# A change to a kernel

A Trainium2 kernel in raw Bass for eight cores. Each change is traced through the code before it is run; then its result is given, and at the end why.

## The inputs

From the reference program:

~~~python
kernel_name = 'mk_rec_standalone_d1_rec_r8_43b0fc'
~~~

The reference program's inputs, by name, type and shape, before any split over the cores:

~~~text
r_dense: float32 [2048, 13]
r_sparse_idx: int32 [2048, 26]
L0_rec_bias: float32 [1, 1]
L0_rec_emb_tables: float32 [26, 12500, 64]
L0_rec_lin_tables: float32 [26, 12500]
L0_rec_Wd: float32 [13, 64]
L0_rec_Wld: float32 [13, 1]
L0_rec_bld: float32 [1]
L0_rec_W1: float32 [1728, 1024]
L0_rec_W2: float32 [1024, 512]
L0_rec_W3: float32 [512, 256]
L0_rec_Wout: float32 [256, 1]
~~~

## The kernel

This version passes the check below.

~~~python
from contextlib import ExitStack
import concourse.bass as bass
from concourse import mybir
F32 = mybir.dt.float32
F32R = mybir.dt.float32r
I32 = mybir.dt.int32
BF16 = mybir.dt.bfloat16
ALU = mybir.AluOpType
ACT = mybir.ActivationFunctionType
AX = mybir.AxisListType
P = 128
CORES = 8
BATCH, FEATURES, VOCAB, DIM, ND = 2048 // CORES, 26, 12500, 64, 13
H1, H2, H3 = 1024, 512, 256
TILES = BATCH // P
ROW = DIM + 1
AUG = ND + 2
FPC = P // DIM
CHUNKS = FEATURES // FPC
PAIR = FPC * ROW
EMB = slice(1, 1 + P)
STEPS = TILES * CHUNKS
BANK = 512
HALVES = H1 // BANK
K2, K3 = H1 // P, H2 // P
PIECE = 2 * P
Q1, Q2 = H1 // PIECE, H2 // PIECE
XRING = 4
STAGES = 4
EARLY = 2
AHEAD = 4
S_SPACED, FILL = 2, 600
DEEP, PLACES = 2, 4
BLOCKS = [(0, 4), (4, 8), (8, 12), (12, 13)]
NB = len(BLOCKS)
PARTS = NB + 1
UNITS = CHUNKS + 1
DENSE_UNIT = 6
UNIT_OF = [c if c < DENSE_UNIT else c + 1 for c in range(CHUNKS)]
W1_PARTS = [(0, 1), (1, 2), (2, 4), (4, 6), (6, 8), (8, 10), (10, 12), (12, 14), (14, 16), (16, 18)]
PART_OF = [next(j for j, (u0, u1) in enumerate(W1_PARTS) if u0 <= u < u1) for u in range(UNITS + 4)]
DENSE_WITH = {8: 0, CHUNKS + 3: 1}
KPU = H1 // H2
ALL_UNITS = UNITS + K2 // KPU
W3_BEHIND = 18
SQUARES_WITH = {CHUNKS + 1: (0, 1), CHUNKS + 2: (2, 3)}
S_HIDDEN1 = CHUNKS
S_LAYER2 = CHUNKS + 1
S_FM = CHUNKS + 2
S_RELU2 = S_LAYER2 + K2
S_LAYER3 = S_RELU2 + 1
FM_SUM, FM_Y = 2, 4
def deepfm(nc, table, idx, dense_t, dense_w, w1, w2, w3, out):
    with ExitStack() as ctx:
        def sb(name, shape, dt):
            return ctx.enter_context(nc.sbuf_tensor(name, shape, dt))
        def sem(name):
            return ctx.enter_context(nc.semaphore(name))
        w1_hi, w1_lo = sb("w1_hi", [P, UNITS, H1], F32R), sb("w1_lo", [P, UNITS, H1], F32R)
        stage = sb("stage", [P, STAGES, H1], F32)
        w2_hi, w2_lo = sb("w2_hi", [P, K2, H2], F32R), sb("w2_lo", [P, K2, H2], F32R)
        w3_all = sb("w3_all", [P, (K3 + 1) * H3], F32)
        w3_sb = w3_all[:, 0:K3 * H3].rearrange("p (k n) -> p k n", n=H3)
        wo = w3_all[:, K3 * H3:]
        raw_idx = sb("raw_idx", [P, TILES, FEATURES], I32)
        feature = sb("feature", [P, TILES, FEATURES], I32)
        table_of = sb("table_of", [P, TILES, FEATURES], F32)
        held_idx = sb("held_idx", [P, TILES, FEATURES], F32)
        rows = sb("rows", [P, TILES, FEATURES], I32)
        emb = sb("emb", [P, TILES, CHUNKS, PAIR], F32)
        ident = sb("ident", [P, P], F32)
        fill = sb("fill", [P, FILL], F32)
        dense = sb("dense", [AUG, BATCH], F32)
        dw = sb("dw", [AUG, P + 1], F32)
        xd = sb("xd", [P, BATCH], F32R)
        x_hi, x_lo = sb("x_hi", [P, XRING, P], F32R), sb("x_lo", [P, XRING, P], F32R)
        hidden1 = sb("hidden1", [P, H1], F32)
        hidden2, products = hidden1[:, 0:H2], hidden1[:, H2:H2 + H3]
        h1_hi, h1_lo = sb("h1_hi", [P, K2, P], F32R), sb("h1_lo", [P, K2, P], F32R)
        h2_t = sb("h2_t", [P, K3, P], F32)
        junk = sb("junk", [P, BANK], BF16)
        part = sb("part", [P, PARTS + 1, PAIR], F32)
        sum_pair = sb("sum_pair", [P, PAIR], F32)
        sum_e = sb("sum_e", [P, DIM], F32)
        linear = sb("linear", [P, TILES], F32)
        sq_parts = sb("sq_parts", [P, TILES, PARTS], F32)
        sq = sb("sq", [P, TILES], F32)
        sum_sq = sb("sum_sq", [P, TILES], F32)
        shallow = sb("shallow", [P, TILES], F32)
        deep = sb("deep", [P, TILES], F32)
        y = sb("y", [P, TILES], F32)
        acc1 = ctx.enter_context(nc.psum_tensor("acc1", [P, TILES, HALVES, BANK], F32))
        late = ctx.enter_context(nc.psum_tensor("late", [P, 2, BANK], F32))
        acc2, acc3 = late[:, 0, :], late[:, 1, :]
        tp = ctx.enter_context(nc.psum_tensor("tp", [P, 2, BANK], F32))
        tpd = tp[:, 1, :]
        s_idx, s_dense = sem("idx_landed"), sem("dense_landed")
        s_w3 = sem("w3_landed")
        s_w1 = [sem(f"w1_landed{j}") for j in range(len(W1_PARTS))]
        s_feature, s_ident, s_zero = sem("feature_numbered"), sem("ident_ready"), sem("part_zeroed")
        s_fill = sem("scratch_filled")
        s_calc, s_rows = sem("rows_chain"), sem("rows_ready")
        s_chunk = [sem(f"chunk_landed{s}") for s in range(STEPS)]
        s_demb, s_xdhi, s_xdlo, s_dpart = (sem("dense_embedded"), sem("xd_hi_ready"), sem("xd_lo_ready"),
                                           sem("dense_sums_copied"))
        s_t, s_xhi, s_xlo, s_xused = sem("transposed"), sem("x_hi_ready"), sem("x_lo_ready"), sem("x_used")
        s_whp, s_whi, s_wlo = sem("w1_hi_in_psum"), sem("w_hi_ready"), sem("w_lo_ready")
        s_sq, s_sums, s_fm = sem("squares_done"), sem("block_sums"), sem("fm_chain")
        s_l1, s_r1a, s_r1v = sem("l1_done"), sem("relu1_act"), sem("relu1_dve")
        s_t1, s_h1hi, s_h1lo = sem("h1_transposed"), sem("h1_hi_ready"), sem("h1_lo_ready")
        s_l2, s_r2a, s_r2v = sem("l2_done"), sem("relu2_act"), sem("relu2_dve")
        s_t2, s_h2a, s_h2v = sem("h2_transposed"), sem("h2_copied_act"), sem("h2_copied_dve")
        s_shallow = sem("shallow_chain")
        s_l3, s_deep, s_y, s_out = sem("l3_done"), sem("deep_ready"), sem("y_ready"), sem("out_landed")
        def xt(s):
            at = s // 2 % (PLACES // 2) * P
            return tp[:, s % 2, at:at + P]
        def piece1_t(t, q):
            if t == 0:
                return acc1[:, 0, q // 2, (q % 2) * PIECE:(q % 2 + 1) * PIECE]
            return tp[:, q, 0:PIECE] if q < 2 else acc1[:, 0, q - 2, 0:PIECE]
        def piece2_t(t, r):
            return acc1[:, 0, r, 0:PIECE] if t == 0 else tp[:, r, 0:PIECE]
        def acc2_half(t, r):
            if t == 0:
                return acc2[:, r * PIECE:(r + 1) * PIECE]
            return (acc2 if r == 0 else acc3)[:, 0:PIECE]
        def acc3_of(t):
            return acc3[:, 0:H3] if t == 0 else acc1[:, 1, 0, 0:H3]
        def unit_parts(u):
            if u < UNITS:
                return w1_hi[:, u, :], w1_lo[:, u, :]
            k = (u - UNITS) * KPU
            return tuple(w[:, k:k + KPU, :].rearrange("p k n -> p (k n)") for w in (w2_hi, w2_lo))
        def rounded(u):
            banks = acc1[:, 1, :, :] if u % 2 == 0 else late[:, :, :]
            return banks.rearrange("p h n -> p (h n)")
        def square_count(t, b):
            return TILES + (NB + 1) * t + b + 1
        def step_done(s):
            t, c = divmod(s, CHUNKS)
            if c == CHUNKS - 1:
                return s_l1, HALVES * (t + 1)
            return s_xused, s - t + 1
        block = ctx.enter_context(nc.Block())
        @block.sync
        def _(sp):
            sp.dma_start(raw_idx[:, :, :], idx.rearrange("(p t) f -> p t f", t=TILES)).then_inc(s_idx, 16)
            for j, (u0, u1) in enumerate(W1_PARTS):
                if u1 > STAGES:
                    sp.wait_ge(s_whi, u1 - STAGES)
                    sp.wait_ge(s_wlo, u1 - STAGES)
                at = u0 % STAGES
                w, first = (w1, 0) if u0 < UNITS else (w2, UNITS)
                sp.dma_start(stage[:, at:at + u1 - u0, :], w[:, (u0 - first) * H1:(u1 - first) * H1].rearrange(
                    "p (u n) -> p u n", n=H1)).then_inc(s_w1[j], 16)
            sp.wait_ge(s_t, W3_BEHIND)
            sp.dma_start(w3_all[:, :], w3).then_inc(s_w3, 16)
            sp.wait_ge(s_y, TILES)
            sp.dma_start(out.rearrange("(p t) o -> p (t o)", t=TILES), y[:, :]).then_inc(s_out, 16)
            sp.wait_ge(s_out, 16)
        @block.gpsimd
        def _(pool):
            pool.iota(feature[:, :, :], pattern=[[0, TILES], [1, FEATURES]], base=0,
                      channel_multiplier=0).then_inc(s_feature, 1)
            pool.memset(ident[:, :], 0.0).then_inc(s_ident, 1)
            pool.wait_ge(s_ident, 1)
            pool.affine_select(out=ident[:, :], in_=ident[:, :], compare_op=ALU.not_equal, fill=1.0, base=0,
                               pattern=[[-1, P]], channel_multiplier=1).then_inc(s_ident, 1)
            pool.wait_ge(s_rows, 1)
            for s in range(STEPS):
                t, c = divmod(s, CHUNKS)
                if s >= AHEAD:
                    pool.wait_ge(s_t, s - AHEAD + 1)
                if s >= S_SPACED:
                    if s > S_SPACED:
                        pool.wait_ge(s_fill, s - S_SPACED)
                    pool.memset(fill[:, :], 0.0).then_inc(s_fill, 1)
                for f in range(FPC):
                    row = rows[:, t, FPC * c + f:FPC * c + f + 1]
                    pool.indirect_dma_start(
                        out=emb[:, t, c, f * ROW:(f + 1) * ROW], out_offset=None, in_=table[:, :],
                        in_offset=bass.IndirectOffsetOnAxis(ap=row, axis=0)).then_inc(s_chunk[s], 16)
        @block.scalar
        def _(act):
            act.dma_start(dw[:, :], dense_w).then_inc(s_dense, 16)
            act.dma_start(dense[:, :], dense_t).then_inc(s_dense, 16)
            def square(before, x, total):
                if before > 0:
                    act.wait_ge(s_sq, before)
                shape = junk[:, 0:x.free_size()]
                if len(x.shape) == 3:
                    shape = shape.rearrange("p (c d) -> p c d", d=x.shape[2])
                nc.scalar.activation(shape, x, ACT.Square, accum_out=total).then_inc(s_sq, 1)
            def dense_squares():
                act.wait_ge(s_dpart, 1)
                for t in range(TILES):
                    square(t, part[:, t * PARTS, ROW:ROW + DIM], sq_parts[:, t, NB:NB + 1])
            def x_step(s):
                act.wait_ge(s_t, s + 1)
                if s >= XRING:
                    act.wait_ge(*step_done(s - XRING))
                nc.scalar.activation(x_hi[:, s % XRING, :], xt(s), ACT.Copy).then_inc(s_xhi, 1)
            def split_weights(u):
                act.wait_ge(s_w1[PART_OF[u]], 16)
                if u >= 2:
                    act.wait_ge(s_wlo, u - 1)
                if u < UNITS:
                    nc.scalar.activation(rounded(u).bitcast(F32R), stage[:, u % STAGES, :],
                                         ACT.Copy).then_inc(s_whp, 1)
                nc.scalar.activation(unit_parts(u)[0], stage[:, u % STAGES, :], ACT.Copy).then_inc(s_whi, 1)
            def block_squares(t, b):
                c0, c1 = BLOCKS[b]
                for cc in range(c0, c1):
                    act.wait_ge(s_chunk[t * CHUNKS + cc], 16 * FPC)
                square(square_count(t, b) - 1, emb[:, t, c0:c1, EMB], sq_parts[:, t, b:b + 1])
            def relu1(t):
                act.wait_ge(s_l1, HALVES * t + 1)
                for q in range(Q1 // 2):
                    nc.scalar.activation(hidden1[:, q * PIECE:(q + 1) * PIECE],
                                         acc1[:, t, 0, q * PIECE:(q + 1) * PIECE], ACT.Relu).then_inc(s_r1a, 1)
            def split1(t):
                for q in range(Q1):
                    act.wait_ge(s_t1, Q1 * t + (q // 2 * 2 + 2 if t == 0 else q + 1))
                    nc.scalar.activation(h1_hi[:, 2 * q:2 * q + 2, :],
                                         piece1_t(t, q).rearrange("p (k n) -> p k n", n=P),
                                         ACT.Copy).then_inc(s_h1hi, 1)
            def relu2(t):
                act.wait_ge(s_l2, 1 if t == 0 else 2)
                nc.scalar.activation(hidden2[:, 0:PIECE], acc2_half(t, 0), ACT.Relu).then_inc(s_r2a, 1)
            def copy2(t):
                act.wait_ge(s_t2, Q2 * t + 1)
                nc.scalar.activation(h2_t[:, 0:2, :], piece2_t(t, 0).rearrange("p (k n) -> p k n", n=P),
                                     ACT.Copy).then_inc(s_h2a, 1)
            def sum_squares(t):
                act.wait_ge(s_fm, FM_SUM * t + 2)
                square(square_count(t, NB) - 1, sum_e[:, :], sum_sq[:, t:t + 1])
            act.wait_ge(s_demb, 1)
            nc.scalar.activation(xd[:, :], tpd[:, 0:BATCH], ACT.Copy).then_inc(s_xdhi, 1)
            split_weights(0)
            dense_squares()
            for u in range(1, EARLY):
                split_weights(u)
            for s in range(STEPS):
                x_step(s)
                if s == S_HIDDEN1 + 1:
                    relu1(0)
                    split1(0)
                if s == S_RELU2 + 1:
                    relu2(0)
                if s == S_RELU2 + 2:
                    copy2(0)
                if s + EARLY < ALL_UNITS:
                    split_weights(s + EARLY)
                for b in SQUARES_WITH.get(s, ()):
                    block_squares(0, b)
                for b, (c0, c1) in enumerate(BLOCKS):
                    if s == CHUNKS + c1 - 1:
                        block_squares(1, b)
                if s == S_FM:
                    sum_squares(0)
            relu1(1)
            split1(1)
            sum_squares(1)
            relu2(1)
            copy2(1)
        @block.vector
        def _(dve):
            def number_rows():
                nc.vector.scalar_tensor_tensor(table_of[:, :, :], raw_idx[:, :, :], 0.0, feature[:, :, :],
                                               ALU.is_lt, ALU.add).then_inc(s_calc, 1)
                nc.vector.tensor_scalar(held_idx[:, :, :], raw_idx[:, :, :], float(VOCAB - 1), float(-VOCAB), ALU.min,
                                        ALU.max).then_inc(s_calc, 1)
                dve.wait_ge(s_calc, 2)
                nc.vector.scalar_tensor_tensor(rows[:, :, :], table_of[:, :, :], float(VOCAB), held_idx[:, :, :],
                                               ALU.mult, ALU.add).then_inc(s_rows, 1)
            def rest(lo, whole, hi):
                return nc.vector.tensor_tensor(lo, whole, hi, ALU.subtract)
            def split_weights(u):
                hi, lo = unit_parts(u)
                if u < UNITS:
                    dve.wait_ge(s_whp, u + 1)
                else:
                    dve.wait_ge(s_whi, u + 1)
                rest(lo, stage[:, u % STAGES, :], rounded(u) if u < UNITS else hi.bitcast(F32)).then_inc(s_wlo, 1)
            def x_step(s):
                dve.wait_ge(s_xhi, s + 1)
                rest(x_lo[:, s % XRING, :], xt(s),
                     x_hi[:, s % XRING, :].bitcast(F32)).then_inc(s_xlo, 1)
            def block_sums(s):
                t, c = divmod(s, CHUNKS)
                for b, (c0, c1) in enumerate(BLOCKS):
                    if c == c1 - 1:
                        for cc in range(c0, c1):
                            dve.wait_ge(s_chunk[t * CHUNKS + cc], 16 * FPC)
                        if t > 0:
                            dve.wait_ge(s_fm, FM_SUM * t)
                        nc.vector.tensor_reduce(part[:, 1 + b, :], emb[:, t, c0:c1, :].rearrange("p c d -> p d c"),
                                                AX.X, ALU.add).then_inc(s_sums, 1)
            def relu1(t):
                dve.wait_ge(s_l1, HALVES * t + 2)
                for q in range(Q1 // 2, Q1):
                    at = (q - Q1 // 2) * PIECE
                    nc.vector.tensor_scalar_max(hidden1[:, q * PIECE:(q + 1) * PIECE],
                                                acc1[:, t, 1, at:at + PIECE], 0.0).then_inc(s_r1v, 1)
            def split1(t):
                for q in range(Q1):
                    dve.wait_ge(s_h1hi, Q1 * t + (q // 2 * 2 + 2 if t == 0 else q + 1))
                    rest(h1_lo[:, 2 * q:2 * q + 2, :], piece1_t(t, q).rearrange("p (k n) -> p k n", n=P),
                         h1_hi[:, 2 * q:2 * q + 2, :].bitcast(F32)).then_inc(s_h1lo, 1)
            def relu2(t):
                if t == 0:
                    dve.wait_ge(s_r2a, 1)
                else:
                    dve.wait_ge(s_l2, 3)
                nc.vector.tensor_scalar_max(hidden2[:, PIECE:2 * PIECE], acc2_half(t, 1), 0.0).then_inc(s_r2v, 1)
            def copy2(t):
                dve.wait_ge(s_t2, Q2 * t + 2)
                nc.vector.tensor_copy(h2_t[:, 2:4, :],
                                      piece2_t(t, 1).rearrange("p (k n) -> p k n", n=P)).then_inc(s_h2v, 1)
            def fm_sums(t):
                dve.wait_ge(s_sums, NB * (t + 1))
                dve.wait_ge(s_zero, 1)
                if t > 0:
                    dve.wait_ge(s_shallow, FM_Y * t)
                nc.vector.tensor_reduce(sum_pair[:, :], part[:, t:t + PARTS, :].rearrange("p n d -> p d n"),
                                        AX.X, ALU.add).then_inc(s_fm, 1)
                dve.wait_ge(s_fm, FM_SUM * t + 1)
                if t > 0:
                    dve.wait_ge(s_sq, square_count(0, NB))
                nc.vector.tensor_tensor(sum_e[:, :], sum_pair[:, 1:1 + DIM], sum_pair[:, ROW:ROW + DIM],
                                        ALU.add).then_inc(s_fm, 1)
            def fm_out(t):
                at = slice(t, t + 1)
                dve.wait_ge(s_sq, square_count(t, NB))
                nc.vector.tensor_reduce(sq[:, at], sq_parts[:, t, :], AX.X, ALU.add).then_inc(s_shallow, 1)
                nc.vector.tensor_tensor(linear[:, at], sum_pair[:, 0:1], sum_pair[:, PAIR - 1:PAIR],
                                        ALU.add).then_inc(s_shallow, 1)
                dve.wait_ge(s_shallow, FM_Y * t + 2)
                nc.vector.tensor_tensor(sq[:, at], sum_sq[:, at], sq[:, at], ALU.subtract).then_inc(s_shallow, 1)
                dve.wait_ge(s_shallow, FM_Y * t + 3)
                nc.vector.scalar_tensor_tensor(shallow[:, at], sq[:, at], 0.5, linear[:, at], ALU.mult,
                                               ALU.add).then_inc(s_shallow, 1)
            def layer4(t):
                dve.wait_ge(s_l3, t + 1)
                if t == 0:
                    dve.wait_ge(s_w3, 16)
                else:
                    dve.wait_ge(s_deep, t)
                nc.vector.scalar_tensor_tensor(products[:, :], acc3_of(t), 0.0, wo[:, :], ALU.max, ALU.mult,
                                               accum_out=deep[:, t:t + 1]).then_inc(s_deep, 1)
                dve.wait_ge(s_deep, t + 1)
                dve.wait_ge(s_shallow, FM_Y * (t + 1))
                nc.vector.tensor_tensor(y[:, t:t + 1], deep[:, t:t + 1], shallow[:, t:t + 1],
                                        ALU.add).then_inc(s_y, 1)
            nc.vector.memset(part[:, 0:PARTS + 1:PARTS, 0:ROW], 0.0).then_inc(s_zero, 1)
            dve.wait_ge(s_feature, 1)
            dve.wait_ge(s_idx, 16)
            number_rows()
            dve.wait_ge(s_xdhi, 1)
            lower = xd[DIM:P, :]
            rest(lower, tpd[DIM:P, 0:BATCH], lower.bitcast(F32)).then_inc(s_xdlo, 1)
            nc.vector.tensor_copy(
                part[:, 0:PARTS + 1:PARTS, ROW:PAIR],
                tpd[:, BATCH:BATCH + TILES * ROW].rearrange("p (t d) -> p t d", d=ROW)).then_inc(s_dpart, 1)
            for u in range(EARLY):
                split_weights(u)
            for s in range(STEPS):
                x_step(s)
                if s == S_HIDDEN1 + 1:
                    relu1(0)
                    split1(0)
                if s == S_RELU2 + 1:
                    relu2(0)
                if s == S_RELU2 + 2:
                    copy2(0)
                if s + EARLY < ALL_UNITS:
                    split_weights(s + EARLY)
                if s == S_LAYER3 + 2:
                    layer4(0)
                block_sums(s)
                if s == S_FM - 1:
                    fm_sums(0)
                if s == S_FM + 2:
                    fm_out(0)
            relu1(1)
            split1(1)
            fm_sums(1)
            fm_out(1)
            relu2(1)
            copy2(1)
            layer4(1)
        @block.tensor
        def _(pe):
            def embed_dense():
                pe.wait_ge(s_dense, 32)
                nc.tensor.matmul(tpd[:, 0:BATCH], dw[:, 0:P], dense[:, :], start=True, stop=True)
                for t in range(TILES):
                    at = BATCH + t * ROW
                    last = nc.tensor.matmul(tpd[:, at:at + ROW], dense[:, t * P:(t + 1) * P], dw[:, DIM:P + 1],
                                            start=True, stop=True)
                last.then_inc(s_demb, 1)
            def dense_products(t):
                if t == 0:
                    pe.wait_ge(s_xdlo, 1)
                    pe.wait_ge(s_whi, DENSE_UNIT + 1)
                    pe.wait_ge(s_wlo, DENSE_UNIT + 1)
                for w in (w1_hi, w1_lo):
                    for half in range(HALVES):
                        nc.tensor.matmul(acc1[:, t, half, :], xd[:, t * P:(t + 1) * P],
                                         w[:, DENSE_UNIT, half * BANK:(half + 1) * BANK], start=False, stop=False,
                                         skip_group_check=True)
            def transpose_chunk(s):
                t, c = divmod(s, CHUNKS)
                pe.wait_ge(s_chunk[s], 16 * FPC)
                if s == 1:
                    pe.wait_ge(s_xdlo, 1)
                    pe.wait_ge(s_dpart, 1)
                if s >= PLACES:
                    pe.wait_ge(s_xlo, s - PLACES + 1)
                nc.tensor.transpose(xt(s), emb[:, t, c, EMB], ident[:, :]).then_inc(s_t, 1)
            def chunk_product(s, x, w, half, start=False, stop=False):
                t, c = divmod(s, CHUNKS)
                return nc.tensor.matmul(acc1[:, t, half, :], x[:, s % XRING, :],
                                        w[:, UNIT_OF[c], half * BANK:(half + 1) * BANK],
                                        start=start, stop=stop, skip_group_check=True)
            def step(s):
                for half in range(HALVES):
                    chunk_product(s, x_hi, w1_hi, half, start=s % CHUNKS == 0)
                if s == 0:
                    transpose_chunk(1)
                if s < CHUNKS:
                    pe.wait_ge(s_wlo, UNIT_OF[s] + 1)
                for half in range(HALVES):
                    chunk_product(s, x_hi, w1_lo, half)
                pe.wait_ge(s_xlo, s + 1)
                for half in range(HALVES):
                    last = chunk_product(s, x_lo, w1_hi, half)
                last.then_inc(s_xused, 1)
                beside(s)
                if s + DEEP < STEPS:
                    transpose_chunk(s + DEEP)
            def last_step(s):
                if s < CHUNKS:
                    pe.wait_ge(s_wlo, UNIT_OF[s] + 1)
                for half in range(HALVES):
                    for w in (w1_hi, w1_lo):
                        chunk_product(s, x_hi, w, half)
                    if half == 0:
                        pe.wait_ge(s_xlo, s + 1)
                    chunk_product(s, x_lo, w1_hi, half, stop=True).then_inc(s_l1, 1)
                if s + DEEP < STEPS:
                    transpose_chunk(s + DEEP)
            def transpose1(t, q):
                if t == 0:
                    pe.wait_ge(s_r1a, Q1 // 2)
                    pe.wait_ge(s_r1v, Q1 // 2)
                elif q < Q1 // 2:
                    pe.wait_ge(s_r1a, Q1 // 2 * t + q + 1)
                else:
                    pe.wait_ge(s_r1v, Q1 // 2 * t + q - Q1 // 2 + 1)
                    pe.wait_ge(s_h2a, 1)
                    pe.wait_ge(s_h2v, 1)
                for k in range(2):
                    at = q * PIECE + k * P
                    last = nc.tensor.transpose(piece1_t(t, q)[:, k * P:(k + 1) * P], hidden1[:, at:at + P],
                                               ident[:, :])
                last.then_inc(s_t1, 1)
            def layer2_products(t, k, at, cols):
                pe.wait_ge(s_h1hi, Q1 * t + k // 2 + 1)
                if t == 0:
                    pe.wait_ge(s_wlo, UNITS + k // KPU + 1)
                for w in (w2_hi, w2_lo):
                    nc.tensor.matmul(at, h1_hi[:, k, :], w[:, k, cols], start=k == 0 and w is w2_hi, stop=False,
                                     skip_group_check=True)
                pe.wait_ge(s_h1lo, Q1 * t + k // 2 + 1)
                last = nc.tensor.matmul(at, h1_lo[:, k, :], w2_hi[:, k, cols], start=False, stop=k == K2 - 1,
                                        skip_group_check=True)
                if k == K2 - 1:
                    last.then_inc(s_l2, 1)
            def layer2_first(k):
                layer2_products(0, k, acc2[:, :], slice(0, H2))
            def layer2_second(r):
                for k in range(K2):
                    layer2_products(1, k, acc2_half(1, r), slice(r * PIECE, (r + 1) * PIECE))
            def transpose2(t, r):
                if r == 0:
                    pe.wait_ge(s_r2a, t + 1)
                else:
                    pe.wait_ge(s_r2v, t + 1)
                for k in range(2):
                    at = r * PIECE + k * P
                    last = nc.tensor.transpose(piece2_t(t, r)[:, k * P:(k + 1) * P], hidden2[:, at:at + P],
                                               ident[:, :])
                last.then_inc(s_t2, 1)
            def layer3(t, r):
                if r == 0:
                    pe.wait_ge(s_h2a, t + 1)
                else:
                    pe.wait_ge(s_h2v, t + 1)
                if t == 0 and r == 0:
                    pe.wait_ge(s_w3, 16)
                for k in (2 * r, 2 * r + 1):
                    last = nc.tensor.matmul(acc3_of(t), h2_t[:, k, :], w3_sb[:, k, :], start=k == 0,
                                            stop=k == K3 - 1)
                if r == Q2 - 1:
                    last.then_inc(s_l3, 1)
            def beside(s):
                if s == S_HIDDEN1:
                    for q in range(Q1):
                        transpose1(0, q)
                if S_LAYER2 <= s < S_LAYER2 + K2:
                    layer2_first(s - S_LAYER2)
                if s == S_RELU2:
                    for r in range(Q2):
                        transpose2(0, r)
                if s == S_LAYER3:
                    for r in range(Q2):
                        layer3(0, r)
            embed_dense()
            pe.wait_ge(s_ident, 2)
            transpose_chunk(0)
            for s in range(STEPS):
                pe.wait_ge(s_xhi, s + 1)
                if s < CHUNKS:
                    pe.wait_ge(s_whi, UNIT_OF[s] + 1)
                if s % CHUNKS == CHUNKS - 1:
                    last_step(s)
                else:
                    step(s)
                if s in DENSE_WITH:
                    dense_products(DENSE_WITH[s])
            for q in range(Q1):
                transpose1(1, q)
            pe.wait_ge(s_deep, 1)
            layer2_second(0)
            layer2_second(1)
            transpose2(1, 0)
            transpose2(1, 1)
            layer3(1, 0)
            layer3(1, 1)
def kernel(**inputs):
    import numpy as np
    import concourse.bacc as bacc
    from concourse.bass_utils import run_bass_kernel_spmd as run
    a = {k: np.asarray(v) for k, v in inputs.items()}
    emb, lin = a["L0_rec_emb_tables"], a["L0_rec_lin_tables"]
    table = np.empty((FEATURES, VOCAB, ROW), np.float32)
    table[0::2, :, 0], table[0::2, :, 1:] = lin[0::2], emb[0::2]
    table[1::2, :, :DIM], table[1::2, :, DIM] = emb[1::2], lin[1::2]
    table = table.reshape(-1, ROW)
    ones = np.ones((CORES * BATCH, AUG - ND), np.float32)
    x = np.concatenate([a["r_dense"], ones], axis=1).reshape(CORES, P, TILES, AUG)
    dense_t = x.transpose(0, 3, 2, 1).reshape(CORES, AUG, BATCH)
    dense_w = np.zeros((AUG, 2 * DIM + 1), np.float32)
    dense_w[:ND, 0:DIM] = a["L0_rec_Wd"]
    dense_w[:ND, DIM:2 * DIM] = a["L0_rec_Wd"]
    dense_w[:ND, 2 * DIM:] = a["L0_rec_Wld"]
    dense_w[ND, 2 * DIM] = a["L0_rec_bld"][0]
    dense_w[ND + 1, 2 * DIM] = a["L0_rec_bias"][0, 0]
    idx = a["r_sparse_idx"].reshape(CORES, BATCH, FEATURES)
    def by_partition(w):
        return np.concatenate(np.split(w, len(w) // P), axis=1)
    w1, w3 = a["L0_rec_W1"], by_partition(a["L0_rec_W3"])
    w3 = np.concatenate([w3, np.repeat(a["L0_rec_Wout"].reshape(1, H3), P, axis=0)], axis=1)
    at = DIM + DENSE_UNIT * P
    units = np.concatenate([w1[DIM:at], w1[0:DIM], w1[0:DIM], w1[at:]])
    shared = {"dense_w": dense_w, "w1": by_partition(units), "w2": by_partition(a["L0_rec_W2"]), "w3": w3}
    cores = [{k: np.ascontiguousarray(v) for k, v in
              {"table": table, "idx": idx[i], "dense_t": dense_t[i], **shared}.items()} for i in range(CORES)]
    nc = bacc.Bacc("TRN2", target_bir_lowering=False, num_devices=CORES)
    args = [nc.dram_tensor(k, v.shape, mybir.dt.from_np(v.dtype), kind="ExternalInput").ap()
            for k, v in cores[0].items()]
    out = nc.dram_tensor("y_out", (BATCH, 1), F32, kind="ExternalOutput").ap()
    deepfm(nc, *args, out)
    results = run(nc, cores, core_ids=list(range(CORES))).results
    return np.concatenate([r["y_out"] for r in results], axis=0)
~~~

## The check

Each version is built for the chip and then run in the instruction-level simulator with its race detector on. The run must end, and the outputs must be finite and agree with the reference within bounds. A version can fail by a data race, a semaphore race, a deadlock, NaN or inf, wrong values, a read of memory that it has not written, or a refusal by the build. The simulator fills memory that was never written with NaN and refuses most reads of bytes that still belong to an earlier tile.

## Change 1, to the kernel above

~~~diff
--- before.py
+++ after.py
@@ -29,7 +29,7 @@
 STAGES = 4
 EARLY = 2
 AHEAD = 4
-S_SPACED, FILL = 2, 600
+S_SPACED, FILL = 2, 330
 DEEP, PLACES = 2, 4
 BLOCKS = [(0, 4), (4, 8), (8, 12), (12, 13)]
 NB = len(BLOCKS)
@@ -88,7 +88,7 @@
         sum_sq = sb("sum_sq", [P, TILES], F32)
         shallow = sb("shallow", [P, TILES], F32)
         deep = sb("deep", [P, TILES], F32)
-        y = sb("y", [P, TILES], F32)
+        y = sb("y", [1, BATCH], F32)
         acc1 = ctx.enter_context(nc.psum_tensor("acc1", [P, TILES, HALVES, BANK], F32))
         late = ctx.enter_context(nc.psum_tensor("late", [P, 2, BANK], F32))
         acc2, acc3 = late[:, 0, :], late[:, 1, :]
@@ -110,11 +110,13 @@
         s_t1, s_h1hi, s_h1lo = sem("h1_transposed"), sem("h1_hi_ready"), sem("h1_lo_ready")
         s_l2, s_r2a, s_r2v = sem("l2_done"), sem("relu2_act"), sem("relu2_dve")
         s_t2, s_h2a, s_h2v = sem("h2_transposed"), sem("h2_copied_act"), sem("h2_copied_dve")
-        s_shallow = sem("shallow_chain")
+        s_shallow, s_yrow = sem("shallow_chain"), sem("y_transposed")
         s_l3, s_deep, s_y, s_out = sem("l3_done"), sem("deep_ready"), sem("y_ready"), sem("out_landed")
         def xt(s):
             at = s // 2 % (PLACES // 2) * P
             return tp[:, s % 2, at:at + P]
+        def yrow(t):
+            return acc1[0:1, 1, 1, 0:P] if t == 0 else tp[0:1, 0, BANK - P:]
         def piece1_t(t, q):
             if t == 0:
                 return acc1[:, 0, q // 2, (q % 2) * PIECE:(q % 2 + 1) * PIECE]
@@ -157,7 +159,7 @@
             sp.wait_ge(s_t, W3_BEHIND)
             sp.dma_start(w3_all[:, :], w3).then_inc(s_w3, 16)
             sp.wait_ge(s_y, TILES)
-            sp.dma_start(out.rearrange("(p t) o -> p (t o)", t=TILES), y[:, :]).then_inc(s_out, 16)
+            sp.dma_start(out.rearrange("b o -> o b"), y[:, :]).then_inc(s_out, 16)
             sp.wait_ge(s_out, 16)
         @block.gpsimd
         def _(pool):
@@ -168,15 +170,17 @@
             pool.affine_select(out=ident[:, :], in_=ident[:, :], compare_op=ALU.not_equal, fill=1.0, base=0,
                                pattern=[[-1, P]], channel_multiplier=1).then_inc(s_ident, 1)
             pool.wait_ge(s_rows, 1)
+            fills = 0
             for s in range(STEPS):
                 t, c = divmod(s, CHUNKS)
                 if s >= AHEAD:
                     pool.wait_ge(s_t, s - AHEAD + 1)
-                if s >= S_SPACED:
-                    if s > S_SPACED:
-                        pool.wait_ge(s_fill, s - S_SPACED)
-                    pool.memset(fill[:, :], 0.0).then_inc(s_fill, 1)
                 for f in range(FPC):
+                    if s >= S_SPACED:
+                        if fills > 0:
+                            pool.wait_ge(s_fill, fills)
+                        pool.memset(fill[:, :], 0.0).then_inc(s_fill, 1)
+                        fills += 1
                     row = rows[:, t, FPC * c + f:FPC * c + f + 1]
                     pool.indirect_dma_start(
                         out=emb[:, t, c, f * ROW:(f + 1) * ROW], out_offset=None, in_=table[:, :],
@@ -349,10 +353,9 @@
                     dve.wait_ge(s_deep, t)
                 nc.vector.scalar_tensor_tensor(products[:, :], acc3_of(t), 0.0, wo[:, :], ALU.max, ALU.mult,
                                                accum_out=deep[:, t:t + 1]).then_inc(s_deep, 1)
-                dve.wait_ge(s_deep, t + 1)
-                dve.wait_ge(s_shallow, FM_Y * (t + 1))
-                nc.vector.tensor_tensor(y[:, t:t + 1], deep[:, t:t + 1], shallow[:, t:t + 1],
-                                        ALU.add).then_inc(s_y, 1)
+            def row_out(t):
+                dve.wait_ge(s_yrow, t + 1)
+                nc.vector.tensor_copy(y[:, t * P:(t + 1) * P], yrow(t)).then_inc(s_y, 1)
             nc.vector.memset(part[:, 0:PARTS + 1:PARTS, 0:ROW], 0.0).then_inc(s_zero, 1)
             dve.wait_ge(s_feature, 1)
             dve.wait_ge(s_idx, 16)
@@ -389,7 +392,9 @@
             fm_out(1)
             relu2(1)
             copy2(1)
+            row_out(0)
             layer4(1)
+            row_out(1)
         @block.tensor
         def _(pe):
             def embed_dense():
@@ -505,6 +510,15 @@
                                             stop=k == K3 - 1)
                 if r == Q2 - 1:
                     last.then_inc(s_l3, 1)
+            def y_row(t, part_of):
+                if part_of is shallow:
+                    pe.wait_ge(s_shallow, FM_Y * (t + 1))
+                else:
+                    pe.wait_ge(s_deep, t + 1)
+                last = nc.tensor.matmul(yrow(t), part_of[:, t:t + 1], ident[:, :],
+                                        start=part_of is shallow, stop=part_of is deep)
+                if part_of is deep:
+                    last.then_inc(s_yrow, 1)
             def beside(s):
                 if s == S_HIDDEN1:
                     for q in range(Q1):
@@ -536,9 +550,13 @@
             layer2_second(0)
             layer2_second(1)
             transpose2(1, 0)
+            y_row(0, shallow)
+            y_row(0, deep)
+            y_row(1, shallow)
             transpose2(1, 1)
             layer3(1, 0)
             layer3(1, 1)
+            y_row(1, deep)
 def kernel(**inputs):
     import numpy as np
     import concourse.bacc as bacc
@@ -550,15 +568,15 @@
     table[1::2, :, :DIM], table[1::2, :, DIM] = emb[1::2], lin[1::2]
     table = table.reshape(-1, ROW)
     ones = np.ones((CORES * BATCH, AUG - ND), np.float32)
-    x = np.concatenate([a["r_dense"], ones], axis=1).reshape(CORES, P, TILES, AUG)
-    dense_t = x.transpose(0, 3, 2, 1).reshape(CORES, AUG, BATCH)
+    x = np.concatenate([a["r_dense"], ones], axis=1).reshape(CORES, TILES, P, AUG)
+    dense_t = x.transpose(0, 3, 1, 2).reshape(CORES, AUG, BATCH)
     dense_w = np.zeros((AUG, 2 * DIM + 1), np.float32)
     dense_w[:ND, 0:DIM] = a["L0_rec_Wd"]
     dense_w[:ND, DIM:2 * DIM] = a["L0_rec_Wd"]
     dense_w[:ND, 2 * DIM:] = a["L0_rec_Wld"]
     dense_w[ND, 2 * DIM] = a["L0_rec_bld"][0]
     dense_w[ND + 1, 2 * DIM] = a["L0_rec_bias"][0, 0]
-    idx = a["r_sparse_idx"].reshape(CORES, BATCH, FEATURES)
+    idx = a["r_sparse_idx"].reshape(CORES, TILES, P, FEATURES).transpose(0, 2, 1, 3).reshape(CORES, BATCH, FEATURES)
     def by_partition(w):
         return np.concatenate(np.split(w, len(w) // P), axis=1)
     w1, w3 = a["L0_rec_W1"], by_partition(a["L0_rec_W3"])
~~~

### Trace

1. The hunks in order:
- `FILL` goes from 600 to 330, so the `fill` tile shrinks.
- `y` goes from `[P, TILES]` to `[1, BATCH]`.
- Semaphore `s_yrow` is new. `yrow(0)` lies in bank acc1[1,1] and `yrow(1)` in tp bank 0, columns 384..511, both on partition 0.
- The output DMA uses `out.rearrange("b o -> o b")`.
- Pool's fills move inside the `f` loop with a counter `fills`.
- `layer4` loses `wait_ge(s_deep, t + 1)`, `wait_ge(s_shallow, ...)` and the add into `y`. `row_out` is added.
- The Vector tail becomes copy2(1), row_out(0), layer4(1), row_out(1).
- PE gains `y_row`, with three calls between `transpose2(1, 0)` and `transpose2(1, 1)` and one at the end.
- The host reorders batch rows for `dense_t` and `idx`.

2. Space. `fill` drops by 270*4 = 1080 bytes per partition and `y` grows from 8 to 1024 bytes, so the total falls slightly. One more semaphore is a small addition to the count.

3. Pool fills. At s=2, f=0, `fills` is 0 and there is no wait. At f=1 the wait is 1, then the counter is 2. At s=25, f=1, 47 fills precede and the wait is 47. Each wait needs every earlier increment, all from Pool, so it has one meaning. `rows` and `emb` are untouched by it.

4. Host order. Row b = t*128+p of a core goes to partition p, tile t. `dense_t` has shape (AUG, TILES*P), so column t*128+p is that row. `idx` becomes (P, TILES, F) flattened, which the device reads as `"(p t) f -> p t f"`. The output row `y[0, t*128+p]` goes to out[b]. The two layouts agree.

5. Operands of `y_row`. The stationary operand is [128,1], the moving one is `ident` [128,128] and the output is [1,128] fp32. The result is the column laid out as a row. The shallow call has `start=True` and the deep call accumulates. For t=1, `transpose2(1,1)` writes tp bank 1 and layer3 writes acc1[1,0] between the two halves, so the written bits of tp bank 0 stay as the shallow matmul set them. The sum is right. `row_out` copies fp32 PSUM to SBUF, which Vector may do.

6. Can `yrow(0)` meet a reader of acc1[1,1]? That bank was read by Vector's `relu1(1)`. PE passed `transpose1(1,3)` on s_r1v >= 2+3-2+1 = 4, which is all four increments. `row_out(0)` reads after s_yrow >= 1, and no later PE write goes there. This bank is ordered.

7. Can `yrow(1)` meet a reader of tp bank 0? `transpose2(1,0)` writes `piece2_t(1,0)` = tp[:,0,0:256] and raises s_t2 to 3. ACT's `copy2(1)` waits `s_t2, Q2 * t + 1` = 3 and then reads tp[:,0,0:256] on all partitions. PE meanwhile issues y_row(0, shallow) (s_shallow >= 4), y_row(0, deep) (s_deep >= 1, already waited for) and y_row(1, shallow) (s_shallow >= 8).

8. Does any of those waits imply that ACT's copy is done? The value s_shallow = 8 comes from Vector's `fm_out(1)`, which stands before `relu2(1)` and depends on ACT only through the squares, issued before ACT's `relu2(1)`. The increment that reports `copy2(1)` is s_h2a = 2, and PE waits for it only in `layer3(1, 0)`, after y_row(1, shallow). So the PE write into tp[0:1,0,384:512] and the ACT read of tp[:,0,0:256] are unordered, in the same bank and the same quadrant 0.

9. The bytes are disjoint; does that save it? The Trainium skill's PSUM page states that two engines on one bank × quadrant collide even at disjoint columns and must be guarded by bank. The kernel elsewhere follows that: `split1(0)` waits for both pieces of a bank, and `acc2_half(1, r)` uses two banks. Here no wait follows it. This is a PSUM bank conflict.

10. The later half, y_row(1, deep), waits s_deep >= 2 and comes after `layer3(1,0)` waited s_h2a 2, so that write does not meet ACT's copy.

11. Removed waits. `layer4(0)` runs at s = S_LAYER3+2 = 25, the last step, and writes `products`, which is hidden1[:,512:768]. Formerly `dve.wait_ge(s_deep, t + 1)` followed directly. Now the next Vector instructions are block_sums(25) and then `relu1(1)`, whose q=2 writes hidden1[:,512:768].

12. What orders those two writes now? `relu1(1)` waits s_l1 >= 4. PE's last_step(25) depends on s_xlo >= 26, from `x_step(25)`, ahead of layer4(0). PE's `pe.wait_ge(s_deep, 1)` comes after all of `transpose1(1, q)`. No split_weights runs at s=25, since 27 exceeds 18. So only queue order stands between two writes to the same bytes. The Trainium skill says Vector's queue is strict FIFO, but also that its drain is no visibility fence for a same-engine read after write. For write after write it states no guarantee. The code guards such reuse itself, with `dve.wait_ge(s_deep, t)` ahead of the second `products` and the s_sq wait ahead of `junk`. This is a second likely report, and it comes earlier in the run.

13. Other dropped order: `deep` and `shallow` are read by PE behind s_deep and s_shallow, and s_y still reaches 2 before the output DMA. No wait cycle arises, since PE's y_row(1, deep) needs layer4(1), which needs layer3(1) and s_yrow = 1, both earlier on PE.

14. Weighing. Arithmetic, layout and progress hold. Two unordered pairs remain: hidden1[:,512:768] written by layer4(0) and relu1(1) without the removed wait, and tp bank 0 written by y_row(1, shallow) beside ACT's copy2(1). Both fall in the data-race class, so a data race is the forecast. The doubt is whether the detector counts same-queue writes and disjoint bytes of one bank.

Verdict before the run: it fails with a data race (chance of passing: 17 in 100).

### Result

The version failed with a data race.

~~~text
RaceCondition: Single-core race (core 0)
WRITE(hidden1) without proper synchronization with prior op WRITE(hidden1) which is DVE instruction #72, but this WRITE is only synchronized with DVE instructions through #71.
Prior Instruction I-756 : DVE TensorScalarPtr wait:S[w3_landed]>=16 out=[dt.float32@hidden1_set+512:[[1024, 128], [1, 256]], dt.float32@deep_set:[[2, 128], [1, 1]]] in=[dt.float32@late_set+512:[[1024, 128], [1, 256]], 0, dt.float32@w3_all_set+1024:[[1280, 128], [1, 256]]] op0=AluOpType.max reverse0=False op1=AluOpType.mult reverse1=False apply_transpose=False is_tensor_scalar_addr=False is_scalar_tensor_tensor=True is_tensor_tensor_scan=False negate_second_output=False  update:S[deep_ready]++1
Current Instruction I-761 : DVE TensorScalarPtr wait:S[l1_done]>=4 out=[dt.float32@hidden1_set+512:[[1024, 128], [1, 256]]] in=[dt.float32@acc1_set+1536:[[2048, 128], [1, 256]], 0] op0=AluOpType.max reverse0=False op1=AluOpType.bypass reverse1=False apply_transpose=False is_tensor_scalar_addr=False is_scalar_tensor_tensor=False is_tensor_tensor_scan=False negate_second_output=False  update:S[relu1_dve]++1
~~~

## Trying a fix

Steps 11 and 12 found this: I-756, DVE #72, is `products` in `layer4(0)`; I-761 is `relu1(1)` at q=2, synchronized only through #71. It needs `s_deep` at 1. Steps 7 to 9 give the second slip: `y_row(1, shallow)` must follow `s_h2a` at 2.

~~~diff
--- before.py
+++ after.py
@@ -304,4 +304,6 @@
             def relu1(t):
                 dve.wait_ge(s_l1, HALVES * t + 2)
+                if t > 0:
+                    dve.wait_ge(s_deep, t)
                 for q in range(Q1 // 2, Q1):
                     at = (q - Q1 // 2) * PIECE
@@ -553,7 +555,7 @@
             y_row(0, shallow)
             y_row(0, deep)
-            y_row(1, shallow)
             transpose2(1, 1)
             layer3(1, 0)
+            y_row(1, shallow)
             layer3(1, 1)
             y_row(1, deep)
~~~

`relu1(1)` now waits for the completion of `layer4(0)`, an earlier Vector instruction, so no cycle arises. The moved `y_row(1, shallow)` stands behind the wait in `layer3(1, 0)` that reports ACT's `copy2(1)`, and still before the deep half; `layer3` accumulates in another bank. The last fill of `s_shallow` comes before `relu2(1)`. No space or semaphore is added. The remaining risk is a fault in the new row matmuls or output layout that the race hid. Chance of passing: 88 in 100.

The patched version passed the check.

The pass confirms that with both hunks nothing else stops this version; it was not run on a chip. The wait in `relu1` cures the reported fault; the move was not tested alone. "must follow `s_h2a`" holds only while `yrow(1)` stays in tp bank 0. `y_row(1, shallow)` loses its place ahead of `transpose2(1, 1)`, and `relu1(1)` its freedom to start before `layer4(0)` completes. The wait could also return to `layer4`.

## Why change 1 failed

The message decides the case: two Vector writes to the same bytes need a proven completion, and queue order is not taken as one. Before the change the deleted `s_deep` wait stood right after the first write and gave that proof.

Whether a chip is harmed is unclear. The Trainium skill's VectorE page measured stale read-after-write without a semaphore, removed by one intervening op. Here both accesses are writes, and the reduction of `block_sums(25)` stands between them.

The trace in hindsight. The forecast was right, and steps 11 and 12 decided it. Step 8 is too narrow where it says that `fm_out(1)` depends on ACT only through the squares: on Vector it also stands behind `split1(1)`, which waits for ACT's `s_h1hi`. Those ACT instructions too come before ACT's `relu2(1)`, so the conclusion of step 8 holds. The message settles one half of step 14's doubt: the detector counts same-queue writes. The other half, disjoint bytes of one bank, stays open, since the report stopped before that pair.

By the code the second fault, of steps 7 to 9, is real, and by the PSUM page's bank × quadrant rule it can harm a chip whenever the two accesses overlap in time. The patched version does not have it: PE passes the `s_h2a` wait in `layer3(1, 0)` before `y_row(1, shallow)`.

To carry over. When a change deletes a consumer together with its waits, list every later conflicting access to buffers the wait had retired, on that engine or on one that relied on its later signals, including scratch that aliases another tensor, and find another wait that proves completion.
